# A change to a kernel

A Trainium2 kernel in raw Bass. Each change is traced through the code before it is run; then its result is given, and at the end why.

## The inputs

The reference program's inputs, by name, type and shape:

~~~text
L0_attn_x: float32 [8, 1024, 256]
L0_attn_w_qkv: float32 [768, 256]
L0_attn_w_proj: float32 [256, 256]
L0_attn_b_proj: float32 [256]
L0_ffn_gate_w: float32 [16, 256]
L0_ffn_gate_b: float32 [16]
L0_ffn_We1: float32 [16, 256, 128]
L0_ffn_be1: float32 [16, 128]
L0_ffn_We2: float32 [16, 128, 256]
L0_ffn_be2: float32 [16, 256]
L0_ffn_We3: float32 [16, 256, 128]
L0_ffn_be3: float32 [16, 128]
L0_ffn_ws1: float32 [256, 256]
L0_ffn_bs1: float32 [256]
L0_ffn_ws2: float32 [256, 256]
L0_ffn_bs2: float32 [256]
L0_ffn_ws3: float32 [256, 256]
L0_ffn_bs3: float32 [256]
~~~

## The kernel

This version passes the check below. Parts that the changes do not touch are left out, as marked.

~~~python
from contextlib import ExitStack
import numpy as np
import concourse.bass as bass
from concourse import mybir
FP32, BF16 = mybir.dt.float32, mybir.dt.bfloat16
I32, U32 = mybir.dt.int32, mybir.dt.uint32
ALU, ACT, AX = mybir.AluOpType, mybir.ActivationFunctionType, mybir.AxisListType
P = 128
BATCHES, SEQ, C = 8, 1024, 256
TOKENS = BATCHES * SEQ
NT = SEQ // P
KC = C // P
E, GROUPS, INTER = 16, 4, 128
PER_GROUP = E // GROUPS
SHARED = 2 * INTER
HALF = SEQ // 2
HEADS, HD = 16, 16
# ... lines 18 to 24 stand in the diff
SPARE_TILES = TILES - 2 * TOKENS // P
XG_ROWS = SPARE + SPARE_TILES * P
TQ = P * 2
BE13, BE2 = 0, E * 2 * INTER
BS2 = BE2 + E * C
BPROJ = BS2 + C
NBIAS = BPROJ + C
LOOPED = (6, 142)
class Names:
    pass
class At:
    def __init__(self, k, q=0, n=4):
        self.k, self.q, self.n = k, q, n
    def __add__(self, d):
        return At(self.k + d, self.q, self.n)
    def times(self, m, d=0):
        if isinstance(self.q, int):
            return m * (self.n * self.q + self.k) + d
        return self.q * (m * self.n) + (m * self.k + d)
    def slot(self, n):
        return self.k % n
    def turn(self, n, m, d=0):
        if isinstance(self.q, int):
            return m * ((self.n * self.q + self.k) // n) + d
        return self.q * (m * (self.n // n)) + (m * (self.k // n) + d)
def wait(eng, sem, count):
    if not isinstance(count, int) or count > 0:
        eng.wait_ge(sem, count)
def apart(eng, passed):
    eng.sem_inc(passed, 1)
class Chain:
    def __init__(self, eng, sem, base=0, passed=None):
        self.eng, self.sem, self.base, self.n, self.passed = eng, sem, base, 0, passed
    def did(self, ins):
        self.n += 1
        ins.then_inc(self.sem, 1)
    def settle(self):
        self.eng.wait_ge(self.sem, self.base + self.n)
        if self.passed is not None:
            apart(self.eng, self.passed)
    def then(self, ins):
        self.did(ins)
        self.settle()
def allocate(nc, ctx):
    m = Names()
    def sb(name, shape, dt=FP32):
        return ctx.enter_context(nc.sbuf_tensor(name, shape, dt))
    m.xres = sb("xres", [P, BATCHES, NT, C])
    m.w13 = sb("w13", [P, E * KC * 2 * INTER])
    m.w2 = sb("w2", [P, E * C])
    m.bias_rows = sb("bias_rows", [P, NBIAS], BF16)
# ... lines 76 to 85 left out
    m.ones3 = sb("ones3", [P, P], BF16)
    m.ones_b = sb("ones_b", [P, P], BF16)
    m.before = sb("before", [P, P], BF16)
    m.rev = sb("rev", [P, E])
    m.earlier = sb("earlier", [P, GROUPS, GROUPS])
    m.region0 = sb("region0", [P, E])
    m.part = sb("part", [P, 1])
    m.tile_no = sb("tile_no", [P, 2])
# ... lines 94 to 96 left out
    m.pad = sb("pad", [P, ROW])
# ... lines 98 to 101 left out
    m.mv = sb("mv", [P, NT, 2])
    m.ve = sb("ve", [P, NT])
    m.rstd = sb("rstd", [P, NT])
    m.mr = sb("mr", [P, NT])
    m.nmr = sb("nmr", [P, NT])
    m.mx = sb("mx", [P, NT])
# ... lines 108 to 116 stand in the diff
    m.pr = sb("pr", [P, NT, E])
    m.sc = sb("sc", [P, NT, E])
    m.ms = sb("ms", [P, NT, E])
    m.e1 = sb("e1", [P, NT, E])
    m.ms2 = sb("ms2", [P, NT, E])
    m.pos = sb("pos", [P, NT, E])
    m.chosen = sb("chosen", [P, 2, NT, E])
# ... lines 124 to 135 left out
    m.weight = sb("weight", [P, 2, NT])
# ... lines 137 to 139 left out
    m.carry = sb("carry", [P, E])
# ... lines 141 to 146 left out
    m.past = sb("past", [P, 2, E])
    m.past_d = sb("past_d", [P, 2, E])
# ... lines 149 to 158 stand in the diff
    m.k_sb = sb("k_sb", [P, 2, C])
    m.v_sb = sb("v_sb", [P, 2, KC, P + 1])
# ... lines 161 to 165 left out
    m.bank = [ctx.enter_context(nc.psum_tensor(f"bank{i}", [P, 512], FP32)) for i in range(8)]
    m.xs = [m.rows[:, h * NT * ROW:(h + 1) * NT * ROW].rearrange("p (i r) -> p i r", i=NT) for h in range(2)]
    m.yl = m.rows[:, 0:2 * NT * C].rearrange("p (k n) -> p k n", k=2)
    m.yl2 = m.w13[:, 0:2 * NT * C].rearrange("p (k n) -> p k n", k=2)
    def part(at, n, width):
        return m.rows[:, at:at + n * width].rearrange("p (n w) -> p n w", n=n)
    m.rin = part(0, 4, ROW)
# ... lines 173 to 177 left out
    m.table = m.xnT[0:1, 0, 0:2 * TQ].bitcast(I32)
    m.gT = m.work[:, 0:2 * HALF].rearrange("p (m n) -> p m n", m=2)
    m.silu = m.work[:, 2 * HALF:4 * HALF].rearrange("p (m n) -> p m n", m=2)
    m.qT = m.work[:, :].rearrange("p (m n) -> p m n", m=2)
    return m
def setup_stage(nc, m, d, sem):
    m.passed = sem("waits_passed")
    made, loaded, split, bounced, zeroed = (sem(n) for n in (
# ... lines 186 to 192 left out
    with nc.Block() as block:
        @block.sync
        def _(sp):
            sp.dma_start(bias_f, d.biases.rearrange("(p f) -> p f", p=P)).then_inc(loaded, 16)
# ... lines 197 to 205 left out
            sp.dma_start(m.bias_rows[0:3, :], d.bias_parts).then_inc(placed, 16)
            sp.wait_ge(placed, 16)
        @block.vector
        def _(dve):
            ch = Chain(dve, chain_s)
            nc.vector.memset(m.bias_rows[:, :].bitcast(U32), 0).then_inc(zeroed, 1)
            dve.wait_ge(loaded, 16)
# ... lines 213 to 224 left out
        def _(pool):
# ... lines 226 to 246 left out
            ch.did(nc.gpsimd.affine_select(out=m.earlier[:], in_=m.earlier[:], compare_op=ALU.is_ge, fill=1.0,
                                           base=0, pattern=[[-1, GROUPS], [1, GROUPS]], channel_multiplier=0))
            hm = m.head_mask[:].rearrange("p (h d) -> p h d", d=HD)
            ch.did(nc.gpsimd.affine_select(out=hm, in_=hm, compare_op=ALU.is_ge, fill=0.0, base=0,
                                           pattern=[[-HD, CH], [0, HD]], channel_multiplier=1))
# ... lines 252 to 258 stand in the diff
            ch.did(nc.gpsimd.affine_select(out=m.head_of[:], in_=m.head_of[:], compare_op=ALU.is_ge, fill=0.0,
# ... lines 260 to 266 stand in the diff
    s.rstd_ready = sem(f"rstd_ready{layer}")
    s.xn_ready = sem(f"xn_ready{layer}")
# ... lines 269 to 271 left out
    s.shift_ready = sem(f"shift_ready{layer}")
# ... lines 273 to 285 left out
    s.pads_ready = sem(f"pads_ready{layer}")
    s.rows_ready = sem(f"rows_ready{layer}")
# ... lines 288 to 293 stand in the diff
        x_in, weights_in = sem("x_in"), sem("ffn_weights_in")
        later_in, spare_out = sem("later_weights_in"), sem("spare_out")
        loads = [(m.gate_w[:], d.gate_w), (m.gate_b[:], d.gate_b), (m.ws1[:], d.ws1), (m.ws3[:], d.ws3),
                 (m.ws2[:], d.ws2), (m.bs1[:], d.bs1), (m.bs3[:], d.bs3)]
    xT_ps, logits_ps, rank_ps = m.bank[0:2], m.bank[2], m.bank[3]
    h1_ps, h3_ps = m.bank[4:6], m.bank[6:8]
    y_ps = [h1_ps[0], h3_ps[0]]
    logits = logits_ps[:, 0:NT * E].rearrange("p (i e) -> p i e", e=E)
    ranks = rank_ps[:, 0:(NT + 1) * E].rearrange("p (i e) -> p i e", e=E)
    def batches(eng, body):
        body(At(0, n=2))
        body(At(1, n=2))
        with eng.Fori(1, BATCHES // 2 - 1) as q:
            body(At(0, q, n=2))
            body(At(1, q, n=2))
        body(At(BATCHES - 2, n=2))
        body(At(BATCHES - 1, n=2))
# ... lines 311 to 320 stand in the diff
                sp.dma_start(dst, src).then_inc(weights_in, 16)
            sp.wait_ge(x_in, 16)
            with sp.Fori(1, BATCHES) as b:
                sp.dma_start(m.xres[:, bass.ds(b, 1), :, :].rearrange("p b j c -> p (b j c)"),
                             xv[bass.ds(b, 1)].rearrange("b p n -> (b p) n")).then_inc(x_in, 16)
                sp.wait_ge(x_in, b * 16 + 16)
                apart(sp, m.passed)
            for dst, src in ((m.w13[:], d.w13), (m.w2[:], d.w2), (m.w_qkv[:], d.w_qkv), (m.w_proj[:], d.w_proj)):
                sp.dma_start(dst, src).then_inc(later_in, 16)
            for i in range(SPARE_TILES):
                sp.dma_start(d.xg[SPARE + i * P:SPARE + (i + 1) * P, :], m.pad[:]).then_inc(spare_out, 16)
# ... lines 332 to 337 stand in the diff
                wait(pe, s.xn_ready, b.times(1, 1))
                for n in range(4):
                    g, c = divmod(n, KC)
                    wait(pe, s.xT_copied, b.times(4, n - 1))
                    for j in range(4):
                        last = nc.tensor.transpose(xT_ps[n % 2][:, j * P:(j + 1) * P],
                                                   m.xs[b.slot(2)][:, 4 * g + j, c * P:(c + 1) * P], m.ident[:])
                    last.then_inc(s.xT_ready, 1)
# ... lines 346 to 352 left out
            def up(b, u):
# ... lines 354 to 384 left out
            transpose(At(0, n=2))
            def body(b):
                gate(b)
# ... lines 388 to 395 stand in the diff
                down(b, 1)
            batches(pe, body)
            pe.wait_ge(s.table_ready, 1)
            for n in range(4):
                last = nc.tensor.matmul(xT_ps[0][:, n * P:(n + 1) * P], m.tabf[:, n:n + 1].to_broadcast([P, P]),
# ... lines 401 to 403 left out
        def _(act):
            def normalise(b):
                wait(act, s.rstd_ready, b.times(1, 1))
                for i in range(NT):
                    last = nc.scalar.activation(
                        m.xs[b.slot(2)][:, i, 0:C], m.xres[:, bass.ds(b.times(1), 1), i, :].rearrange("p b c -> p (b c)"),
                        ACT.Identity, bias=m.nmr[:, i:i + 1], scale=m.rstd[:, i:i + 1])
                last.then_inc(s.xn_ready, 1)
            def copy_xT(b):
                for n in range(4):
                    g, c = divmod(n, KC)
                    wait(act, s.xT_ready, b.times(4, n + 1))
                    nc.scalar.copy(m.xnT[:, c, g * HALF:(g + 1) * HALF], xT_ps[n % 2][:]).then_inc(s.xT_copied, 1)
            def silu(b, u):
                mi = u % 2
                wait(act, s.h1_ready, b.times(4, u + 1))
                nc.scalar.activation(m.silu[:, mi, :], h1_ps[mi][:], ACT.Silu,
                                     bias=m.bs1[:, mi:mi + 1]).then_inc(s.silu_ready, 1)
            def body(b):
                wait(act, s.shift_ready, b.times(1, 1))
# ... lines 424 to 432 stand in the diff
            if layer == 0:
                act.wait_ge(weights_in, 16 * len(loads))
            normalise(At(0, n=2))
            copy_xT(At(0, n=2))
            batches(act, body)
        @block.vector
        def _(dve):
            def stats(b):
                if layer == 0:
                    wait(dve, x_in, b.times(16, 16))
                apart(dve, m.passed)
                for i in range(NT):
                    last = nc.vector.bn_stats(
                        m.stat[:, i, :], m.xres[:, bass.ds(b.times(1), 1), i, :].rearrange("p b c -> p (b c)"))
                return last
            def aggregate():
                for i in range(NT):
                    last = nc.vector.bn_aggr(m.mv[:, i, :], m.stat[:, i, :])
                last.then_inc(s.stats_ready, 1)
            def gated(b, u):
                mi = u % 2
                wait(dve, s.h3_ready, b.times(4, u + 1))
                wait(dve, s.silu_ready, b.times(4, u + 1))
                nc.vector.scalar_tensor_tensor(m.gT[:, mi, :], h3_ps[mi][:], m.bs3[:, mi:mi + 1], m.silu[:, mi, :],
                                               ALU.add, ALU.mult).then_inc(s.gated_ready, 1)
            def add_shared(b, k):
                wait(dve, s.y_ready, b.times(4, k + 1))
# ... lines 460 to 478 stand in the diff
                ch.then(TT(m.lo[:], pairs[:, :, :, 0], pairs[:, :, :, 1], ALU.min))
                ch.did(TT(m.t1[:], m.hi[:, :, 0:1], m.hi[:, :, 1:2], ALU.max))
                ch.did(TT(m.mn[:], m.hi[:, :, 0:1], m.hi[:, :, 1:2], ALU.min))
                ch.then(TT(m.ml[:], m.lo[:, :, 0:1], m.lo[:, :, 1:2], ALU.max))
                ch.then(TT(m.t2[:], m.mn[:], m.ml[:], ALU.max))
                ch.then(TT(m.gs[:], m.t1[:], m.t2[:], ALU.add))
            def group_mask(b, ch):
# ... lines 486 to 490 left out
                ch.then(TT(m.eq[:], m.eq[:], earlier, ALU.mult))
                ch.then(TT(m.gt[:], m.gt[:], m.eq[:], ALU.add))
                ch.then(TR(m.rk[:], m.gt[:], AX.X, ALU.add))
                ch.then(nc.vector.tensor_scalar(m.cap[:], m.rk[:].rearrange("p i g -> p (i g)"), 1.5, -2e38,
                                                ALU.subtract, ALU.mult))
                ch.then(TT(m.ms[:].rearrange("p i (g u) -> p (i g) u", u=PER_GROUP),
# ... lines 497 to 513 stand in the diff
                for k in range(2):
                    last = TT(m.prod[:, k], m.chosen[:, k], m.pr[:], ALU.mult)
                ch.then(last)
                TR(m.weight[:].rearrange("p k i -> p (k i)"), flat, AX.X, ALU.add).then_inc(s.weights_ready, 1)
            def slots(b, ch):
# ... lines 519 to 521 left out
                TT(m.carry[:], m.carry[:], ranks[:, NT, :], ALU.add).then_inc(s.rank_read, 1)
# ... lines 523 to 525 left out
                ch.then(TR(m.slot_f[:].rearrange("p k i -> p (k i)"), m.prod[:].rearrange("p k i e -> p (k i) e"),
                           AX.X, ALU.add))
                nc.vector.tensor_copy(m.slots[:, b.slot(2)], m.slot_f[:]).then_inc(s.slots_ready, 1)
                wait(dve, s.rank_read, b.times(1, 1))
            def body(b):
                ch = Chain(dve, s.route_steps, b.times(ROUTE_STEPS, 1))
# ... lines 532 to 552 stand in the diff
                add_shared(b, 2)
                add_shared(b, 3)
                assert ch.n == ROUTE_STEPS, ch.n
            ch = Chain(dve, s.route_steps)
            if layer == 0:
                dve.wait_ge(weights_in, 16 * len(loads))
            nc.vector.tensor_copy(m.carry[:], m.region0[:])
            ch.then(stats(At(0, n=2)))
            aggregate()
# ... lines 562 to 568 stand in the diff
            ch.then(nc.vector.tensor_copy(m.nt[:], m.cs[:]))
            ch.did(nc.vector.tensor_scalar(m.delta[:], m.nt[:], float(-P), float(REGION), ALU.mult, ALU.add))
            a, b_, step = m.nt, m.inc_a, 1
            while step < E:
                ch.did(nc.vector.tensor_copy(b_[:, 0:step], a[:, 0:step]))
                ch.then(TT(b_[:, step:], a[:, step:], a[:, 0:E - step], ALU.add))
                a, b_, step = b_, (m.inc_b if b_ is m.inc_a else m.inc_a), 2 * step
            inc = a[:].rearrange("p (o e) -> p o e", o=1).to_broadcast([P, 2, E])
            no = m.tile_no[:].rearrange("p (j o) -> p j o", o=1).to_broadcast([P, 2, E])
            ch.then(TT(m.past[:], no, inc, ALU.is_ge))
# ... lines 579 to 591 stand in the diff
                wait(pool, s.stats_ready, b.times(1, 1))
                wait(pool, scattered[b.slot(2)], b.turn(2, 16 * 2 * NT))
                apart(pool, m.passed)
                ch.then(nc.gpsimd.tensor_scalar(m.ve[:], m.mv[:, :, 1], LN_EPS, None, ALU.add))
                ch.then(nc.gpsimd.tensor_tensor(m.rstd[:], m.ve[:], m.minus_half[:], ALU.pow))
                ch.then(nc.gpsimd.tensor_tensor(m.mr[:], m.mv[:, :, 0], m.rstd[:], ALU.mult))
# ... lines 598 to 615 stand in the diff
                    for i in range(NT):
                        nc.gpsimd.indirect_dma_start(
                            out=d.xg, out_offset=bass.IndirectOffsetOnAxis(ap=m.slots[:, b.slot(2), k, i:i + 1], axis=0),
                            in_=xs[:, i, :], in_offset=None).then_inc(scattered[b.slot(2)], 16)
            small = dict(allow_small_or_imprecise_dtypes=True)
# ... lines 621 to 634 stand in the diff
    s.rT_copied = sem(f"rT_copied{layer}")
    s.rh_ready = sem(f"rh_ready{layer}")
# ... lines 637 to 641 left out
    s.ry_scaled = sem(f"ry_scaled{layer}")
    s.rmeta_ready = sem(f"rmeta_ready{layer}")
    s.rmeta_steps = sem(f"rmeta_steps{layer}")
# ... lines 645 to 655 stand in the diff
            step(At(t))
    def real(t):
        return not isinstance(t.q, int) or 0 <= t.k < TILES
    with nc.Block() as block:
        @block.sync
        def _(sp):
            def load(t):
                wait(sp, s.rT_ready, t.times(1, -3))
                wait(sp, s.rmeta_ready, t.times(1, -3))
                apart(sp, m.passed)
                row = sp.value_load(m.table[0:1, bass.ds(t.times(1, TQ), 1)], min_val=0, max_val=XG_ROWS - P)
                sp.dma_start(m.rin[:, t.slot(4), :], d.xg[bass.ds(row, P), :]).then_inc(rows_in[t.slot(4)], 16)
# ... lines 668 to 673 stand in the diff
                    wait(pe, rows_in[a.slot(4)], a.turn(4, 16, 16))
                    wait(pe, s.rT_copied, a.times(1, -1))
                    for c in range(KC):
                        last = nc.tensor.transpose(rT_ps[a.slot(2)][:, c * P:(c + 1) * P],
# ... lines 678 to 692 stand in the diff
                    wait(pe, s.rgated_ready, g.times(1, 1))
                    wait(pe, s.rgT_copied, g.times(1, -1))
                    nc.tensor.transpose(gT_ps[g.slot(2)][:, 0:P], m.rg[:, g.slot(2), :],
# ... lines 696 to 710 stand in the diff
                a = t + 1
                if real(a):
                    wait(act, s.rT_ready, a.times(1, 1))
                    wait(act, s.rh_ready, a.times(1, -1))
                    nc.scalar.copy(m.rT[:, a.slot(2), :], rT_ps[a.slot(2)][:, 0:C]).then_inc(s.rT_copied, 1)
# ... lines 716 to 721 left out
                if real(g):
                    wait(act, s.rgT_ready, g.times(1, 1))
                    wait(act, s.ry_ready, g.times(1, -1))
                    nc.scalar.copy(m.rgT[:, g.slot(2), :], gT_ps[g.slot(2)][:, 0:P]).then_inc(s.rgT_copied, 1)
            steps(act, step)
# ... lines 727 to 738 stand in the diff
                    wait(dve, rows_out[y.slot(4)], y.turn(4, 16))
# ... lines 740 to 763 stand in the diff
                apart(pool, m.passed)
                nc.gpsimd.indirect_dma_start(
# ... lines 766 to 777 stand in the diff
    s = Names()
    s.routed_in = sem("routed_in")
    s.combined = sem("combined")
    s.a_stats_ready = sem("a_stats_ready")
    s.a_rstd_ready = sem("a_rstd_ready")
    s.a_xn_ready = sem("a_xn_ready")
# ... lines 784 to 798 left out
    s.a_rstd_steps = sem("a_rstd_steps")
    s.v_ones = sem("v_ones")
    xT_ps, kv_ps, ctx_ps, q_ps = (m.bank[2 * n:2 * n + 2] for n in range(4))
# ... lines 802 to 805 left out
        body(At(0, n=1))
# ... lines 807 to 809 left out
    def is_last(b):
        return isinstance(b.q, int) and b.k == BATCHES - 1
    with nc.Block() as block:
        @block.sync
        def _(sp):
            yv = d.yt.rearrange("(k b p j) c -> b p k (j c)", k=2, b=BATCHES, p=P)
            def load(b):
                wait(sp, s.combined, b.times(1))
                sp.dma_start(m.yl, yv[bass.ds(b.times(1), 1)].rearrange("b p k n -> (b p) k n")
                             ).then_inc(s.routed_in, 16)
            batches(sp, load)
        @block.tensor
        def _(pe):
            def transpose(b):
                wait(pe, s.a_xn_ready, b.times(1, 1))
                for n in range(4):
                    g, c = divmod(n, KC)
                    wait(pe, s.a_xT_copied, b.times(4, n - 1))
                    for j in range(4):
                        last = nc.tensor.transpose(xT_ps[n % 2][:, j * P:(j + 1) * P],
                                                   xn[:, 4 * g + j, c * P:(c + 1) * P], m.ident[:])
                    last.then_inc(s.a_xT_ready, 1)
# ... lines 832 to 894 left out
                        project(b, i - 2)
            transpose(At(0, n=1))
# ... lines 897 to 915 stand in the diff
                    nc.scalar.activation(m.k_sb[:, i % 2, :], kv_ps[i % 2][:, 0:C], ACT.Relu)
# ... lines 917 to 936 stand in the diff
        def _(dve):
            STEPS = 2 + 2 * NT
            TT = nc.vector.tensor_tensor
            def combine(b, ch):
                x = m.xres[:, bass.ds(b.times(1), 1), :, :].rearrange("p b i c -> p (b i c)")
                wait(dve, s.routed_in, b.times(16, 16))
                ch.then(TT(x, x, m.yl[:, 0, :], ALU.add))
                TT(x, x, m.yl[:, 1, :], ALU.add).then_inc(s.combined, 1)
                wait(dve, s.combined, b.times(1, 1))
                apart(dve, m.passed)
                for i in range(NT):
                    last = nc.vector.bn_stats(
                        m.stat[:, i, :], m.xres[:, bass.ds(b.times(1), 1), i, :].rearrange("p b c -> p (b c)"))
                ch.did(last)
                ch.settle()
                apart(dve, m.passed)
                for i in range(NT):
                    last = nc.vector.bn_aggr(m.mv[:, i, :], m.stat[:, i, :])
                last.then_inc(s.a_stats_ready, 1)
            def mixer(b):
                wait(dve, s.ctx_ready, b.times(NT, NT))
                for c in range(KC):
                    TT(m.mix[:, c, 0:P], ctx_ps[c][:, 0:P], m.head_mask[:], ALU.mult)
                    last = nc.vector.tensor_scalar(m.mix[:, c, P:W], m.head_of[:], ctx_ps[c][:, P:P + 1], None,
                                                   ALU.mult)
                last.then_inc(s.mixer_ready, 1)
            def scale(b, i, ch):
# ... lines 964 to 968 left out
                TT(m.o_sb[:, i % 2, :].rearrange("p (c h d) -> p c h d", c=KC, h=CH),
                   o[:, :, 0:P].rearrange("p c (h d) -> p c h d", h=CH),
                   m.z[:, i % 2].rearrange("p c (h o) -> p c h o", o=1).to_broadcast([P, KC, CH, HD]),
                   ALU.mult).then_inc(s.out_scaled, 1)
            def add(b, i):
                wait(dve, s.proj_ready, b.times(NT, i + 1))
                x = m.xres[:, bass.ds(b.times(1), 1), i, :].rearrange("p b c -> p (b c)")
                TT(x, x, proj_ps[i % 2][:, 0:C], ALU.add).then_inc(s.proj_added, 1)
# ... lines 977 to 986 stand in the diff
                    if i >= 2:
                        add(b, i - 2)
            batches(dve, body)
        @block.gpsimd
        def _(pool):
            def rstd(b):
                ch = Chain(pool, s.a_rstd_steps, b.times(3), m.passed)
                wait(pool, s.a_stats_ready, b.times(1, 1))
                apart(pool, m.passed)
                ch.then(nc.gpsimd.tensor_scalar(m.ve[:], m.mv[:, :, 1], LN_EPS, None, ALU.add))
                ch.then(nc.gpsimd.tensor_tensor(m.rstd[:], m.ve[:], m.minus_half[:], ALU.pow))
                ch.then(nc.gpsimd.tensor_tensor(m.mr[:], m.mv[:, :, 0], m.rstd[:], ALU.mult))
                nc.gpsimd.tensor_scalar(m.nmr[:], m.mr[:], -1.0, None, ALU.mult).then_inc(s.a_rstd_ready, 1)
            batches(pool, rstd)
def final_stage(nc, m, d, sem):
# ... lines 1002 to 1005 left out
        body(At(0, n=2))
        body(At(1, n=2))
# ... lines 1008 to 1010 left out
    with nc.Block() as block:
        @block.sync
        def _(sp):
            yv = d.yt.rearrange("(k b p j) c -> b p k (j c)", k=2, b=BATCHES, p=P)
            def load(b):
                wait(sp, added, b.times(1, -1))
                sp.dma_start(buf[b.slot(2)], yv[bass.ds(b.times(1), 1)].rearrange("b p k n -> (b p) k n")
                             ).then_inc(routed_in[b.slot(2)], 16)
            batches(sp, load)
        @block.vector
        def _(dve):
            def body(b):
                x = m.xres[:, bass.ds(b.times(1), 1), :, :].rearrange("p b i c -> p (b i c)")
                y = buf[b.slot(2)]
                wait(dve, routed_in[b.slot(2)], b.turn(2, 16, 16))
                Chain(dve, steps_s, b.times(1)).then(nc.vector.tensor_tensor(x, x, y[:, 0, :], ALU.add))
                nc.vector.tensor_tensor(x, x, y[:, 1, :], ALU.add).then_inc(added, 1)
            batches(dve, body)
        @block.scalar
        def _(act):
            ov = d.out.rearrange("b (p j) c -> b p (j c)", p=P)
            def store(b):
                wait(act, added, b.times(1, 1))
                act.dma_start(ov[bass.ds(b.times(1), 1)].rearrange("b p n -> (b p) n"),
                              m.xres[:, bass.ds(b.times(1), 1), :, :].rearrange("p b i c -> p (b i c)")
                              ).then_inc(stored, 16)
            batches(act, store)
            act.wait_ge(stored, 16 * BATCHES)
def build(nc, drams):
# ... lines 1040 to 1043 left out
    d.w13 = drams["w13"]
    d.w2 = drams["w2"]
# ... lines 1046 to 1054 left out
    d.xg = nc.dram_tensor("expert_rows", (XG_ROWS, ROW), FP32, kind="Internal").ap()
# ... lines 1056 to 1059 left out
        def sem(name):
            return ctx.enter_context(nc.semaphore(name))
# ... lines 1062 to 1068 left out
def kernel(**inputs):
# ... lines 1070 to 1073 left out
    def chunks(w):
        return w.reshape(-1, P, w.shape[1]).transpose(1, 0, 2)
    w13 = np.concatenate([a[f + "We1"], a[f + "We3"]], axis=2)
    be13 = np.concatenate([a[f + "be1"], a[f + "be3"]], axis=1)
    laid = {
# ... lines 1079 to 1085 stand in the diff
        "ws2": chunks(a[f + "ws2"]),
        "bs1": a[f + "bs1"].reshape(KC, P).T,
        "bs3": a[f + "bs3"].reshape(KC, P).T,
# ... lines 1089 to 1103 left out
~~~

## The check

Each version is built for the chip and then run in the instruction-level simulator with its race detector on. The run must end, and the outputs must be finite and agree with the reference within bounds. A version can fail by a data race, a semaphore race, a deadlock, NaN or inf, wrong values, a read of memory that it has not written, or a refusal by the build. The simulator fills memory that was never written with NaN and refuses most reads of bytes that still belong to an earlier tile.

## Change 1, to the kernel above

~~~diff
--- before.py
+++ after.py
@@ -18,7 +18,7 @@
 CH = P // HD
 LN_EPS = 1e-5
 EPS = float(np.finfo(np.float32).eps)
-ROW = C + 4
+ROW = C + 5
 REGION = TOKENS + P
 TILES = 2 * TOKENS // P + E
 SPARE = E * REGION
@@ -108,9 +108,8 @@
     m.sm = sb("sm", [P, NT])
     m.rs = sb("rs", [P, NT])
     m.m1 = sb("m1", [P, NT])
-    m.r1 = sb("r1", [P, NT])
+    m.rr = sb("rr", [P, 2, NT])
     m.m2 = sb("m2", [P, NT])
-    m.r2 = sb("r2", [P, NT])
     m.tok = sb("tok", [P, NT])
     m.sh = sb("sh", [P, NT, E])
     m.ex = sb("ex", [P, NT, E])
@@ -149,10 +148,10 @@
     m.tabf = sb("tabf", [P, 4])
     m.tabr = sb("tabr", [P, 2])
     m.first = sb("first", [P, 2])
-    m.pad_to = sb("pad_to", [P, E], U32)
+    m.pad_to = sb("pad_to", [P, E], I32)
     m.expert_of = sb("expert_of", [P, TILES])
     m.rf = sb("rf", [P, 4, 2])
-    m.rw2 = sb("rw2", [P, 4, 2])
+    m.rw0 = sb("rw0", [P, 4])
     m.rw = sb("rw", [P, 4])
     m.rdest = sb("rdest", [P, 4], U32)
     m.xn = sb("xn", [P, NT, C])
@@ -252,7 +251,7 @@
             ch.did(nc.gpsimd.affine_select(out=m.head_of[:], in_=m.head_of[:], compare_op=ALU.is_ge, fill=0.0,
                                            base=0, pattern=[[-HD, CH]], channel_multiplier=1))
             ch.did(nc.gpsimd.memset(m.pad[:, C:C + 1], float(2 * TOKENS)))
-            ch.did(nc.gpsimd.memset(m.pad[:, C + 1:C + 2], -1.0))
+            ch.did(nc.gpsimd.memset(m.pad[:, C + 1:C + 3], -1.0))
             ch.settle()
             ch.did(nc.gpsimd.affine_select(out=hm, in_=hm, compare_op=ALU.is_ge, fill=0.0, base=HD - 1,
                                            pattern=[[HD, CH], [0, HD]], channel_multiplier=-1))
@@ -260,7 +259,7 @@
                                            base=HD - 1, pattern=[[HD, CH]], channel_multiplier=-1))
             ch.settle()
 ROUTE_STEPS = 35
-META_STEPS = 7
+META_STEPS = 6
 def ffn_route_stage(nc, m, d, sem, layer):
     s = Names()
     s.stats_ready = sem(f"stats_ready{layer}")
@@ -288,6 +287,7 @@
     s.table_ready = sem(f"table_ready{layer}")
     s.route_steps = sem(f"route_steps{layer}")
     s.meta_steps = sem(f"meta_steps{layer}")
+    s.meta_written = sem(f"meta_written{layer}")
     scattered = [sem(f"scattered{layer}_{h}") for h in range(2)]
     padded = sem(f"padded{layer}")
     if layer == 0:
@@ -311,10 +311,7 @@
     def is_last(b):
         return isinstance(b.q, int) and b.k == BATCHES - 1
     with nc.Block() as block:
-        @block.sync
-        def _(sp):
-            if layer:
-                return
+        def load_all(sp):
             xv = d.x.rearrange("b (p j) c -> b p (j c)", p=P)
             sp.dma_start(m.xres[:, 0, :, :].rearrange("p j c -> p (j c)"), xv[0]).then_inc(x_in, 16)
             for dst, src in loads:
@@ -332,6 +329,17 @@
             sp.wait_ge(weights_in, 16 * len(loads))
             sp.wait_ge(later_in, 64)
             sp.wait_ge(spare_out, 16 * SPARE_TILES)
+        @block.sync
+        def _(sp):
+            if layer == 0:
+                load_all(sp)
+            sp.wait_ge(s.pads_ready, 1)
+            _, starts = nc.values_load_multi_w_load_instructions(
+                m.pad_to[0:1, :], engines=(sp.engine,), min_val=0, max_val=SPARE - P,
+                skip_runtime_bounds_check_because="a region holds a row for every token and a tile more")
+            for start in starts:
+                sp.dma_start(d.xg[bass.ds(start, P), :], m.pad[:]).then_inc(padded, 16)
+            sp.wait_ge(padded, 16 * E)
         @block.tensor
         def _(pe):
             def transpose(b):
@@ -388,8 +396,8 @@
                 up(b, 0)
                 up(b, 1)
                 down(b, 0)
+                up(b, 2)
                 rank(b)
-                up(b, 2)
                 up(b, 3)
                 if not is_last(b):
                     transpose(b + 1)
@@ -424,9 +432,9 @@
                 nc.scalar.activation(m.ex[:], m.sh[:], ACT.Exp).then_inc(s.exp_ready, 1)
                 silu(b, 0)
                 silu(b, 1)
+                silu(b, 2)
                 if not is_last(b):
                     normalise(b + 1)
-                silu(b, 2)
                 silu(b, 3)
                 if not is_last(b):
                     copy_xT(b + 1)
@@ -460,19 +468,19 @@
                 x = m.xres[:, bass.ds(b.times(1), 1), 2 * k:2 * k + 2, :].rearrange("p b t c -> p (b t c)")
                 nc.vector.scalar_tensor_tensor(x, y_ps[k % 2][:], 0.5, x, ALU.mult, ALU.add).then_inc(s.y_added, 1)
             def per_tile(ap):
-                return ap[:].rearrange("p (i o) -> p i o", o=1).to_broadcast([P, NT, E])
+                return ap.rearrange("p (i o) -> p i o", o=1).to_broadcast([P, NT, E])
             def per_expert(ap):
                 return ap[:].rearrange("p (o e) -> p o e", o=1).to_broadcast([P, NT, E])
             TT, TR = nc.vector.tensor_tensor, nc.vector.tensor_reduce
             def scores(b, ch):
                 wait(dve, s.logits_ready, b.times(1, 1))
                 ch.then(TR(m.mx[:], logits, AX.X, ALU.max))
-                TT(m.sh[:], logits, per_tile(m.mx), ALU.subtract).then_inc(s.shift_ready, 1)
+                TT(m.sh[:], logits, per_tile(m.mx[:]), ALU.subtract).then_inc(s.shift_ready, 1)
             def groups(b, ch):
                 wait(dve, s.exp_ready, b.times(1, 1))
                 ch.then(TR(m.sm[:], m.ex[:], AX.X, ALU.add))
                 ch.then(nc.vector.reciprocal(m.rs[:], m.sm[:]))
-                ch.then(TT(m.pr[:], m.ex[:], per_tile(m.rs), ALU.mult))
+                ch.then(TT(m.pr[:], m.ex[:], per_tile(m.rs[:]), ALU.mult))
                 ch.then(TT(m.sc[:], m.pr[:], per_expert(m.gate_b), ALU.add))
                 pairs = m.sc[:].rearrange("p i (g u v) -> p (i g) u v", u=2, v=2)
                 ch.did(TT(m.hi[:], pairs[:, :, :, 0], pairs[:, :, :, 1], ALU.max))
@@ -497,17 +505,17 @@
                            m.sc[:].rearrange("p i (g u) -> p (i g) u", u=PER_GROUP),
                            m.cap[:].rearrange("p (n o) -> p n o", o=1).to_broadcast([P, NT * GROUPS, PER_GROUP]),
                            ALU.min))
-            def choose(ch, scores_ap, best, k, r):
+            def choose(ch, scores_ap, best, k):
                 ch.then(TR(best[:], scores_ap, AX.X, ALU.max))
-                ch.then(TT(m.e1[:], scores_ap, per_tile(best), ALU.is_equal))
+                ch.then(TT(m.e1[:], scores_ap, per_tile(best[:]), ALU.is_equal))
                 ch.then(TT(m.e1[:], m.e1[:], per_expert(m.rev), ALU.mult))
-                ch.then(TR(r[:], m.e1[:], AX.X, ALU.max))
-                ch.then(TT(m.chosen[:, k], per_expert(m.rev), per_tile(r), ALU.is_equal))
+                ch.then(TR(m.rr[:, k], m.e1[:], AX.X, ALU.max))
+                ch.then(TT(m.chosen[:, k], per_expert(m.rev), per_tile(m.rr[:, k]), ALU.is_equal))
             def second(b, ch):
                 ch.then(nc.vector.scalar_tensor_tensor(
                     m.ms2[:].rearrange("p i e -> p (i e)"), m.chosen[:, 0].rearrange("p i e -> p (i e)"), -3e38,
                     m.ms[:].rearrange("p i e -> p (i e)"), ALU.mult, ALU.add))
-                choose(ch, m.ms2[:], m.m2, 1, m.r2)
+                choose(ch, m.ms2[:], m.m2, 1)
                 TT(m.sel[:, 0:NT, :], m.chosen[:, 0], m.chosen[:, 1], ALU.add).then_inc(s.sel_ready, 1)
             def weights(b, ch):
                 flat = m.prod[:].rearrange("p k i e -> p (k i) e")
@@ -532,21 +540,21 @@
                 scores(b, ch)
                 groups(b, ch)
                 gated(b, 0)
+                if is_last(b):
+                    ch.then(nc.vector.tensor_copy(m.first[:], m.tile_no[:]))
+                else:
+                    ch.then(stats(b + 1))
+                    wait(dve, s.rstd_ready, b.times(1, 1))
+                    apart(dve, m.passed)
+                    aggregate()
+                gated(b, 1)
                 group_mask(b, ch)
-                choose(ch, m.ms[:], m.m1, 0, m.r1)
-                gated(b, 1)
+                add_shared(b, 0)
+                wait(dve, s.meta_written, b.times(1))
+                choose(ch, m.ms[:], m.m1, 0)
+                add_shared(b, 1)
                 second(b, ch)
                 weights(b, ch)
-                add_shared(b, 0)
-                add_shared(b, 1)
-                if not is_last(b):
-                    last = stats(b + 1)
-                else:
-                    last = nc.vector.tensor_copy(m.first[:], m.tile_no[:])
-                ch.then(last)
-                if not is_last(b):
-                    apart(dve, m.passed)
-                    aggregate()
                 gated(b, 2)
                 slots(b, ch)
                 gated(b, 3)
@@ -562,7 +570,7 @@
             batches(dve, body)
             ch = Chain(dve, s.route_steps, BATCHES * ROUTE_STEPS + 1)
             dve.wait_ge(s.rank_read, BATCHES)
-            ch.did(nc.vector.tensor_scalar(m.pad_to[:], m.carry[:], m.part[:], None, ALU.add))
+            nc.vector.tensor_copy(m.pad_to[:], m.carry[:]).then_inc(s.pads_ready, 1)
             ch.then(TT(m.nt[:], m.carry[:], m.region0[:], ALU.subtract))
             ch.then(nc.vector.tensor_scalar(m.ci[:], m.nt[:], float(P - 1), None, ALU.add))
             ch.then(nc.vector.tensor_scalar(m.cs[:], m.ci[:], 7, None, ALU.arith_shift_right))
@@ -579,13 +587,13 @@
             ch.did(TR(m.tabr[:], m.past[:], AX.X, ALU.add))
             ch.then(TT(m.past_d[:], m.past[:], m.delta[:].rearrange("p (o e) -> p o e", o=1).to_broadcast([P, 2, E]),
                        ALU.mult))
-            ch.did(nc.vector.tensor_scalar(m.tabf[:, 0:2], m.tabr[:], float(E - 1), None, ALU.min))
+            ch.did(nc.vector.tensor_scalar(m.tabf[:, 0:2], m.tabr[:], float(E - 1), float(C), ALU.min, ALU.mult))
             ch.then(TR(m.first[:], m.past_d[:], AX.X, ALU.add))
             nc.vector.scalar_tensor_tensor(m.tabf[:, 2:4], m.tile_no[:], float(P), m.first[:], ALU.mult,
                                            ALU.add).then_inc(s.table_ready, 1)
             dve.wait_ge(s.rows_ready, 1)
             nc.vector.tensor_copy(m.table, xT_ps[0][0:1, :])
-            nc.vector.tensor_copy(m.expert_of[:], xT_ps[0][:, 0:TILES])
+            nc.vector.tensor_scalar(m.expert_of[:], xT_ps[0][:, 0:TILES], 1.0 / C, None, ALU.mult)
         @block.gpsimd
         def _(pool):
             def rstd(b, ch):
@@ -598,18 +606,18 @@
                 nc.gpsimd.tensor_scalar(m.nmr[:], m.mr[:], -1.0, None, ALU.mult).then_inc(s.rstd_ready, 1)
             def body(b):
                 ch = Chain(pool, s.meta_steps, b.times(META_STEPS, 3), m.passed)
+                if not is_last(b):
+                    rstd(b + 1, ch)
                 xs = m.xs[b.slot(2)]
                 wait(pool, s.xn_ready, b.times(1, 1))
                 wait(pool, s.weights_ready, b.times(1, 1))
                 apart(pool, m.passed)
                 ch.did(nc.gpsimd.tensor_copy(xs[:, :, C:C + 1], m.tok[:].rearrange("p (i o) -> p i o", o=1)))
-                ch.did(nc.gpsimd.tensor_scalar(xs[:, :, C + 1:C + 2], m.r1[:].rearrange("p (i o) -> p i o", o=1),
+                ch.did(nc.gpsimd.tensor_scalar(xs[:, :, C + 1:C + 3], m.rr[:].rearrange("p k i -> p i k"),
                                                -1.0, float(E), ALU.mult, ALU.add))
-                ch.then(nc.gpsimd.tensor_scalar(xs[:, :, C + 2:C + 4], m.weight[:].rearrange("p k i -> p i k"),
+                ch.then(nc.gpsimd.tensor_scalar(xs[:, :, C + 3:C + 5], m.weight[:].rearrange("p k i -> p i k"),
                                                 0.5, None, ALU.mult))
-                ch.then(nc.gpsimd.tensor_scalar(m.tok[:], m.tok[:], float(SEQ), None, ALU.add))
-                if not is_last(b):
-                    rstd(b + 1, ch)
+                nc.gpsimd.tensor_scalar(m.tok[:], m.tok[:], float(SEQ), None, ALU.add).then_inc(s.meta_written, 1)
                 wait(pool, s.slots_ready, b.times(1, 1))
                 apart(pool, m.passed)
                 for k in range(2):
@@ -621,14 +629,8 @@
             nc.gpsimd.iota(m.tok[:], [[1, NT]], base=0, channel_multiplier=NT, **small)
             rstd(At(0, n=2), Chain(pool, s.meta_steps, 0, m.passed))
             batches(pool, body)
-            pool.wait_ge(s.route_steps, BATCHES * ROUTE_STEPS + 2)
-            for e in range(E):
-                nc.gpsimd.indirect_dma_start(
-                    out=d.xg, out_offset=bass.IndirectOffsetOnAxis(ap=m.pad_to[:, e:e + 1], axis=0),
-                    in_=m.pad[:], in_offset=None).then_inc(padded, 16)
             for h in range(2):
                 pool.wait_ge(scattered[h], 16 * NT * BATCHES)
-            pool.wait_ge(padded, 16 * E)
 def routed_stage(nc, m, d, sem, layer):
     s = Names()
     s.rT_ready = sem(f"rT_ready{layer}")
@@ -645,11 +647,13 @@
     rows_in = [sem(f"rows_in{layer}_{n}") for n in range(4)]
     rows_out = [sem(f"rows_out{layer}_{n}") for n in range(4)]
     rT_ps, h_ps, gT_ps, y_ps = (m.bank[2 * n:2 * n + 2] for n in range(4))
-    def steps(eng, step):
+    def steps(eng, step, begin=None):
         lo, hi = LOOPED
         for t in range(-1, lo):
             step(At(t))
         with eng.Fori(0, (hi - lo) // 4) as q:
+            if begin:
+                begin(q)
             for r in range(4):
                 step(At(lo + r, q))
         for t in range(hi, TILES + 2):
@@ -668,6 +672,16 @@
             steps(sp, lambda t: load(t) if real(t) else None)
         @block.tensor
         def _(pe):
+            values = []
+            def begin(q):
+                _, loaded = nc.values_load_multi_w_load_instructions(
+                    m.table[0:1, bass.ds(q * 4 + (LOOPED[0] - 2), 6)], engines=(pe.engine,),
+                    min_val=0, max_val=(E - 1) * C, skip_runtime_bounds_check_because="the table's making bounds them")
+                values[:] = loaded
+            def weights_at(t):
+                if not isinstance(t.q, int):
+                    return values[t.k - (LOOPED[0] - 2)]
+                return pe.value_load(m.table[0:1, t.k:t.k + 1], min_val=0, max_val=(E - 1) * C)
             def step(t):
                 a = t + 1
                 if real(a):
@@ -678,15 +692,15 @@
                                                    m.rin[:, a.slot(4), c * P:(c + 1) * P], m.ident[:])
                     last.then_inc(s.rT_ready, 1)
                 if real(t):
-                    e = pe.value_load(m.table[0:1, bass.ds(t.times(1), 1)], min_val=0, max_val=E - 1)
+                    e = weights_at(t)
                     wait(pe, s.rT_copied, t.times(1, 1))
                     wait(pe, s.rgated_ready, t.times(1, -1))
                     h = h_ps[t.slot(2)][:, 0:2 * INTER]
                     for c in range(KC):
                         nc.tensor.matmul(h, m.rT[:, t.slot(2), c * P:(c + 1) * P],
-                                         m.w13[:, bass.ds(e * (KC * 2 * INTER) + c * 2 * INTER, 2 * INTER)],
+                                         m.w13[:, c * E * C:(c + 1) * E * C][:, bass.ds(e, C)],
                                          start=c == 0, stop=False)
-                    nc.tensor.matmul(h, m.ones3[:], m.bias_rows[:, bass.ds(e * (2 * INTER) + BE13, 2 * INTER)],
+                    nc.tensor.matmul(h, m.ones3[:], m.bias_rows[:, BE13:BE13 + E * C][:, bass.ds(e, C)],
                                      start=False, stop=True).then_inc(s.rh_ready, 1)
                 g = t + -1
                 if real(g):
@@ -696,15 +710,15 @@
                                         m.ident[:]).then_inc(s.rgT_ready, 1)
                 y = t + -2
                 if real(y):
-                    e = pe.value_load(m.table[0:1, bass.ds(y.times(1), 1)], min_val=0, max_val=E - 1)
+                    e = weights_at(y)
                     wait(pe, s.rgT_copied, y.times(1, 1))
                     wait(pe, s.ry_scaled, y.times(1, -1))
                     nc.tensor.matmul(y_ps[y.slot(2)][:, 0:C], m.rgT[:, y.slot(2), :],
-                                     m.w2[:, bass.ds(e * C, C)], start=True, stop=False)
+                                     m.w2[:, bass.ds(e, C)], start=True, stop=False)
                     nc.tensor.matmul(y_ps[y.slot(2)][:, 0:C], m.ones3[:],
-                                     m.bias_rows[:, bass.ds(e * C + BE2, C)],
+                                     m.bias_rows[:, BE2:BE2 + E * C][:, bass.ds(e, C)],
                                      start=False, stop=True).then_inc(s.ry_ready, 1)
-            steps(pe, step)
+            steps(pe, step, begin)
         @block.scalar
         def _(act):
             def step(t):
@@ -727,12 +741,26 @@
         @block.vector
         def _(dve):
             def step(t):
+                a, y = t + 1, t + -2
+                n = a.slot(4)
+                r, flag = m.rin[:, n, :], m.rf[:, n, :]
+                ch = Chain(dve, s.rmeta_steps, a.times(2))
+                if real(a):
+                    wait(dve, rows_in[n], a.turn(4, 16, 16))
+                    wait(dve, rows_out[n], a.turn(4, 16))
+                    ch.did(nc.vector.tensor_tensor(flag, r[:, C + 1:C + 3],
+                                                   m.expert_of[:, bass.ds(a.times(1), 1)].to_broadcast([P, 2]),
+                                                   ALU.is_equal))
                 if real(t):
                     wait(dve, s.rsilu_ready, t.times(1, 1))
                     wait(dve, s.rgT_ready, t.times(1, -1))
                     nc.vector.tensor_tensor(m.rg[:, t.slot(2), :], h_ps[t.slot(2)][:, INTER:2 * INTER],
                                             m.rsilu[:, t.slot(2), :], ALU.mult).then_inc(s.rgated_ready, 1)
-                y = t + -2
+                if real(a):
+                    ch.settle()
+                    nc.vector.tensor_scalar(m.rdest[:, n:n + 1], flag[:, 1:2], float(TOKENS), r[:, C:C + 1],
+                                            ALU.mult, ALU.add)
+                    ch.did(nc.vector.tensor_scalar(m.rw0[:, n:n + 1], flag[:, 0:1], r[:, C + 3:C + 4], None, ALU.mult))
                 if real(y):
                     wait(dve, s.ry_ready, y.times(1, 1))
                     wait(dve, s.rmeta_ready, y.times(1, 1))
@@ -740,24 +768,13 @@
                     nc.vector.tensor_scalar(m.ry[:, y.slot(4), :], y_ps[y.slot(2)][:, 0:C],
                                             m.rw[:, y.slot(4):y.slot(4) + 1], None,
                                             ALU.mult).then_inc(s.ry_scaled, 1)
+                if real(a):
+                    ch.settle()
+                    nc.vector.scalar_tensor_tensor(m.rw[:, n:n + 1], flag[:, 1:2], r[:, C + 4:C + 5],
+                                                   m.rw0[:, n:n + 1], ALU.mult, ALU.add).then_inc(s.rmeta_ready, 1)
             steps(dve, step)
         @block.gpsimd
         def _(pool):
-            def meta(t):
-                n = t.slot(4)
-                r = m.rin[:, n, :]
-                ch = Chain(pool, s.rmeta_steps, t.times(5), m.passed)
-                wait(pool, rows_in[n], t.turn(4, 16, 16))
-                wait(pool, s.ry_scaled, t.times(1, -3))
-                wait(pool, rows_out[n], t.turn(4, 16))
-                ch.then(nc.gpsimd.tensor_tensor(m.rf[:, n, 1:2], r[:, C + 1:C + 2],
-                                                m.expert_of[:, bass.ds(t.times(1), 1)], ALU.subtract))
-                ch.then(nc.gpsimd.tensor_scalar(m.rf[:, n, 0:1], m.rf[:, n, 1:2], 0.0, None, ALU.is_equal))
-                ch.then(nc.gpsimd.tensor_scalar(m.rf[:, n, 1:2], m.rf[:, n, 0:1], -1.0, 1.0, ALU.mult, ALU.add))
-                ch.then(nc.gpsimd.tensor_tensor(m.rw2[:, n, :], m.rf[:, n, :], r[:, C + 2:C + 4], ALU.mult))
-                ch.did(nc.gpsimd.tensor_tensor(m.rw[:, n:n + 1], m.rw2[:, n, 0:1], m.rw2[:, n, 1:2], ALU.add))
-                nc.gpsimd.tensor_scalar(m.rdest[:, n:n + 1], m.rf[:, n, 1:2], float(TOKENS), r[:, C:C + 1],
-                                        ALU.mult, ALU.add).then_inc(s.rmeta_ready, 1)
             def scatter(y):
                 wait(pool, s.ry_scaled, y.times(1, 1))
                 wait(pool, s.rmeta_ready, y.times(1, 1))
@@ -766,12 +783,7 @@
                     out=d.yt, out_offset=bass.IndirectOffsetOnAxis(ap=m.rdest[:, y.slot(4):y.slot(4) + 1], axis=0),
                     in_=m.ry[:, y.slot(4), :], in_offset=None,
                     bounds_check=2 * TOKENS - 1, oob_is_err=False).then_inc(rows_out[y.slot(4)], 16)
-            def step(t):
-                if real(t):
-                    meta(t)
-                if real(t + -2):
-                    scatter(t + -2)
-            steps(pool, step)
+            steps(pool, lambda t: scatter(t + -2) if real(t + -2) else None)
             for n in range(4):
                 pool.wait_ge(rows_out[n], 16 * (TILES // 4))
 def attention_stage(nc, m, d, sem):
@@ -897,19 +909,22 @@
             batches(pe, body)
         @block.scalar
         def _(act):
-            def normalise(b):
+            def normalise(b, tiles):
                 wait(act, s.a_rstd_ready, b.times(1, 1))
-                for i in range(NT):
+                for i in tiles:
                     last = nc.scalar.activation(
                         xn[:, i, :], m.xres[:, bass.ds(b.times(1), 1), i, :].rearrange("p b c -> p (b c)"),
                         ACT.Identity, bias=m.nmr[:, i:i + 1], scale=m.rstd[:, i:i + 1])
-                last.then_inc(s.a_xn_ready, 1)
+                if i == NT - 1:
+                    last.then_inc(s.a_xn_ready, 1)
             def copy_xT(b):
                 for n in range(4):
                     g, c = divmod(n, KC)
                     wait(act, s.a_xT_ready, b.times(4, n + 1))
                     nc.scalar.copy(m.xnT[:, c, g * HALF:(g + 1) * HALF], xT_ps[n % 2][:]).then_inc(s.a_xT_copied, 1)
             def body(b):
+                if not is_last(b):
+                    at = dict(zip(range(NT // 2 + 1, NT), (range(0, 3), range(3, 6), range(6, NT))))
                 for i in range(NT):
                     wait(act, s.kv_ready, b.times(NT, i + 1))
                     wait(act, s.ctx_ready, b.times(NT, i - 1))
@@ -917,20 +932,21 @@
                     nc.scalar.copy(m.v_sb[:, i % 2, :, 0:P],
                                    kv_ps[i % 2][:, C:2 * C].rearrange("p (c n) -> p c n", c=KC)
                                    ).then_inc(s.kv_copied, 1)
+                    if not is_last(b) and i in at:
+                        normalise(b + 1, at[i])
                 for n in range(4):
                     g, mi = divmod(n, 2)
                     wait(act, s.q_ready, b.times(4, n + 1))
                     nc.scalar.activation(m.qT[:, mi, g * HALF:(g + 1) * HALF], q_ps[n % 2][:],
                                          ACT.Relu).then_inc(s.q_copied, 1)
                 if not is_last(b):
-                    normalise(b + 1)
                     copy_xT(b + 1)
                 for i in range(NT):
                     wait(act, s.oT_ready, b.times(NT, i + 1))
                     wait(act, s.proj_ready, b.times(NT, i - 1))
                     nc.scalar.copy(m.oT[:, i % 2, :], oT_ps[i % 2][:, 0:C]).then_inc(s.oT_copied, 1)
             act.wait_ge(s.v_ones, 1)
-            normalise(At(0, n=1))
+            normalise(At(0, n=1), range(NT))
             copy_xT(At(0, n=1))
             batches(act, body)
         @block.vector
@@ -977,10 +993,10 @@
             nc.vector.memset(m.v_sb[:], 1.0).then_inc(s.v_ones, 1)
             combine(At(0, n=1), Chain(dve, s.a_steps))
             def body(b):
-                mixer(b)
                 ch = Chain(dve, s.a_steps, b.times(STEPS, 2))
                 if not is_last(b):
                     combine(b + 1, ch)
+                mixer(b)
                 for i in range(NT + 2):
                     if i < NT:
                         scale(b, i, ch)
@@ -1079,7 +1095,7 @@
         "x": a["L0_attn_x"],
         "gate_w": chunks(a[f + "gate_w"].T),
         "gate_b": np.broadcast_to(a[f + "gate_b"], (P, E)),
-        "w13": w13.reshape(E, KC, P, 2 * INTER).transpose(2, 0, 1, 3).reshape(P, -1),
+        "w13": w13.reshape(E, KC, P, 2 * INTER).transpose(2, 1, 0, 3).reshape(P, -1),
         "w2": a[f + "We2"].transpose(1, 0, 2).reshape(P, -1),
         "ws1": chunks(a[f + "ws1"]),
         "ws3": chunks(a[f + "ws3"]),
~~~

### Trace

1. Hunks in order.
 - ROW 260→261. `r1`/`r2` become `rr [P,2,NT]`. `pad_to` becomes I32. `rw2` becomes `rw0`. The pad memset covers C+1:C+3.
 - META_STEPS 7→6, and a new semaphore `meta_written`.
 - Route SP: `load_all`, then pad DMAs from registers on `padded`.
 - Route PE and ACT: `up(b,2)` moves before `rank`, and `silu(b,2)` before `normalise(b+1)`.
 - Route DVE: `choose` writes `rr`. stats/aggregate and `add_shared` move earlier. There are new waits on `rstd_ready` and `meta_written`.
 - Table: experts are scaled by C, and `expert_of` is divided by C.
 - Route Pool: `rstd(b+1)` goes first; the pad scatters are removed.
 - Routed stage: PE takes six register values per loop trip; meta moves from Pool to DVE.
 - Attention: ACT `normalise` is split inside the kv loop; DVE `combine(b+1)` moves before `mixer(b)`.
 - Host: w13 is laid out (P, KC, E, 2I).

2. Row format. Columns are C for the token, C+1:C+3 for `E - rr` (two experts), and C+3:C+5 for the weights; the width is 261. The routed reads are `r[:, C:C + 1]`, `r[:, C + 1:C + 3]`, `r[:, C + 3:C + 4]` and `r[:, C + 4:C + 5]`. A pad row has experts -1, so both flags are 0 and its destination is 16384, above the bound 16383, so it is dropped. The size of `m.rows` is left out.

3. Weight addressing. Expert e gives e*256, at most 3840. The `w13` slice is 4096 wide, and 3840+256 = 4096 fits. `transpose(2, 1, 0, 3)` puts chunk c at c*4096, as read. `BE13` and `BE2` follow the same form. Multiplying by 1.0/256 restores e exactly.

4. Register window. The load starts at 4q+4 with 6 values. In the loop t.k = 6..9 gives indices 2..5, and y.k = 4..7 gives 0..3. At q=0, t=6 takes table entry 6. At q=33, t=141 takes 4*33+9 = 141. Outside the loop the absolute t.k is used. These agree.

5. Route Pool counts. rstd(0) gives 3. A body gives 3 (rstd) + 2 + 1 = 6, so base 6b+3 holds. Is the `tok` update settled before the next body reads it? The next body waits on `weights_ready` b+2, and DVE body(b+1) passed `wait(dve, s.meta_written, b.times(1))` before its weights. This orders it, and the same wait keeps `choose` from overwriting `rr`, and `weights` from overwriting `weight`, too early.

6. Route `rstd(b+1)` is now ahead of the `xn_ready` wait. Could it overwrite `nmr` while ACT normalise(b) reads it? It needs `stats_ready` b+2, incremented after gated(b,0) and after the `logits_ready` wait. The logits come from PE, whose transposes waited on `xn_ready` b+1. Ordered. Could aggregate(b+1) overwrite `mv` under Pool's rstd(b)? `wait(dve, s.rstd_ready, b.times(1, 1))` stands just before it and covers this.

7. Route order of PE and DVE. down(b,0) fills `y_ps` (banks 4 and 6), and up(b,2) reuses them. DVE now does `add_shared` 0 and 1 before `second`, and PE runs rank after up(b,2), so `sel_ready` is not needed earlier than it is given. ACT's silu(b,2) ahead of normalise(b+1) needs only these steps. No cycle appears; the waits inside `up` are left out. The DVE chain has the same members, so 35 stands.

8. Pads. `pad_to` gets `carry`, SP waits on `pads_ready` 1, and each DMA writes P rows from that row on, disjoint from the scattered rows. `wait_ge(padded, 16 * E)` takes the full count of 256. Pool's removed wait on `route_steps` is replaced by `pads_ready`.

9. Routed DVE meta. For a: flag (count 2a+1), settle, `rdest`, `rw0` (2a+2), settle, `rw` with `rmeta_ready`. The `rows_out[n]` wait for a-4 at step a-1 is met by a scatter whose `ry_scaled` DVE gave one step earlier. SP's `rmeta_ready` wait frees `rin` only after `rw` has read C+4. Nothing hangs.

10. copy_xT(b) already waited for all four groups of transposes of `xn`(b), so that write is ordered. It needs combine(b+1) early, which is why DVE moved it.

11. Attention DVE, first trip. Before the loop, `combine(At(0, n=1), ...)` ends with bn_aggr into `m.mv` and `last.then_inc(s.a_stats_ready, 1)`. Then body(0) runs combine(1) at once. What does it wait for? `routed_in` 32, its own chain counts, and `combined` 2. SP's load(1) waits only for `combined` 1, which DVE itself increments. Neither involves Pool or ACT. After stats(1) it writes `m.mv` again.
 Meanwhile Pool rstd(0), released by `a_stats_ready` 1, reads `m.mv[:, :, 1]` and later `m.mv[:, :, 0]` for `mr`. No wait on `a_rstd_ready` appears in `combine`. Previously mixer(0) stood between: its `ctx_ready` wait depended on the kv products, hence on xn(0) and rstd(0). That wait now comes after combine(1).

12. The same gap on the next buffers. Pool rstd(1) waits only for `a_stats_ready` 2 and then writes `m.rstd` and `m.nmr`. ACT normalise(0) reads both as bias and scale for eight activations, and Pool has no wait on `a_xn_ready`. These accesses too are unordered at b=0. The engines are independent processors that order only through semaphores, as the Trainium skill's architecture page states, so a long DMA in between does not order them.

13. Later trips. For b=1, DVE finished add(0, 7), which waits on `proj_ready`. That appears to follow oT copies that ACT issues after normalise(1), so combine(2) is ordered there (the PE lines are left out). Only the first trip is open, and it occurs in every run that reaches attention.

14. Weighing: the route stage received an explicit `rstd_ready` wait for its moved aggregate, while the attention stage received none for the same move. Values may well come out right in time, since the batch-1 load is long, but `mv`, then `rstd`/`nmr`, have unordered accesses across Pool, DVE and ACT. The race detector should report this in attention. No earlier fault was found in the printed lines.

Verdict before the run: it fails with a data race (chance of passing: 6 in 100).

### Result

The version failed with a data race.

~~~text
RaceCondition: Single-core race (core 0)
WRITE(mv) without proper synchronization with prior op READ(mv) which is Pool instruction #365, but this WRITE is only synchronized with Pool instructions through #364.
Prior Instruction I-5566 :  PL TensorScalarPtr out=[dt.float32@ve_set:[[8, 128], [1, 8]]] in=[dt.float32@mv_set+1:[[16, 128], [2, 8]], 0.00001] op0=AluOpType.add reverse0=False op1=AluOpType.bypass reverse1=False apply_transpose=False is_tensor_scalar_addr=False is_scalar_tensor_tensor=False is_tensor_tensor_scan=False negate_second_output=False  update:S[a_rstd_steps]++1
Current Instruction I-5132 : DVE BNStatsAggregate out=[dt.float32@mv_set:[[16, 128], [1, 2]]] in=[dt.float32@stat_set:[[48, 128], [1, 6]]] 
~~~

## Trying a fix

Steps 11 and 12 found it. I-5132 is `combine(1)`'s `bn_aggr` writing `mv`; Pool #365, I-5566, is `rstd(0)`'s read of it. Missing are `combine`'s wait on `a_rstd_ready` and, for `rstd`/`nmr`, Pool's wait on `a_xn_ready`.

~~~diff
--- before.py
+++ after.py
@@ -966,4 +966,5 @@
                 ch.did(last)
                 ch.settle()
+                wait(dve, s.a_rstd_ready, b.times(1))
                 apart(dve, m.passed)
                 for i in range(NT):
@@ -1009,4 +1010,5 @@
                 ch = Chain(pool, s.a_rstd_steps, b.times(3), m.passed)
                 wait(pool, s.a_stats_ready, b.times(1, 1))
+                wait(pool, s.a_xn_ready, b.times(1))
                 apart(pool, m.passed)
                 ch.then(nc.gpsimd.tensor_scalar(m.ve[:], m.mv[:, :, 1], LN_EPS, None, ALU.add))
~~~

Before batch b's aggregate, DVE now waits until Pool has finished `rstd(b-1)`; before Pool rewrites `rstd` and `nmr`, ACT has finished `normalise(b-1)`. At batch 0 both waits vanish. Every awaited increment belongs to an earlier batch and comes from `rstd` or `normalise`, which need nothing that DVE or Pool issues behind the new wait, so no cycle appears, and the chain counts and memory stay the same. What remains is a second fault later in attention or in layer 1, where some PE lines are left out; that weighs less than the closed gaps. Chance of passing: 88 in 100.

The patched version passed the check.

The pass confirms that the two waits together close the reported race and leave none that the check finds; it does not test either alone, and the patched version was not run on a chip. The patch cures the fault. `combine` stays ahead of `mixer`. The wait on `a_xn_ready` also holds Pool's `m.ve` instruction, though ACT reads only `m.rstd` and `m.nmr`; it could stand just before the write of `m.rstd`.

## Why change 1 failed

Two engines are ordered only by semaphores, as the Trainium skill's architecture page states, so a single-buffered tile needs a wait that reaches back to its last reader. Before the change `mixer(b)` stood in front of `combine(b + 1, ch)`, and its `ctx_ready` wait very likely reached back through PE and ACT to that reader; the PE lines are left out. A chip is exposed too, though the batch load between makes actual corruption there unlikely (not run).

The trace in hindsight. The forecast was right. Steps 11 and 12 decided it, and both hold by the printed code: step 11 names the reported pair. Step 12's pair was never reported, and no run tested its wait alone. The result settles that the long load orders nothing for the checker. The pass of the patched version agrees with the closures of steps 5 to 9. Step 7 rested partly on left-out lines of `up`, and step 13 on left-out PE lines.

To carry over. When a producer for the next batch is moved ahead of a wait on another engine, list each reused tile it rewrites or lets a later engine rewrite, and find for each the wait, direct or through a chain of engines, that shows that the last readers of those bytes on other engines have finished, on the first trip as well.
